# A change to a kernel

A Trainium2 kernel in Tile for eight cores. Each change is traced through the code before it is run; then its result is given, and at the end why.

## The inputs

From the reference program:

~~~python
kernel_name = 'mk_flamingo_gated_d1_seqx_r8_3b777a'
~~~

The reference program's inputs, by name, type and shape, before any split over the cores:

~~~text
x: bfloat16 [4, 256, 128]
ctx_2048: bfloat16 [4, 256, 256]
mask_BxS2_fk1: bfloat16 [4, 256]
g_xattn: bfloat16 [1]
g_ffn: bfloat16 [1]
L0_xattn_W_src: bfloat16 [256, 256]
L0_xattn_b_src: bfloat16 [256]
L0_xattn_W_tgt: bfloat16 [128, 128]
L0_xattn_b_tgt: bfloat16 [128]
L0_xattn_W_out: bfloat16 [128, 256]
L0_xattn_b_out: bfloat16 [128]
L0_ffn_router_w: bfloat16 [128, 8]
L0_ffn_router_b: bfloat16 [8]
L0_ffn_w1: bfloat16 [8, 128, 1024]
L0_ffn_b1: bfloat16 [8, 1024]
L0_ffn_w2: bfloat16 [8, 512, 128]
L0_ffn_b2: bfloat16 [8, 128]
~~~

## The kernel

This version passes the check below.

~~~python
from concourse import bass, mybir
BF = mybir.dt.bfloat16
F32 = mybir.dt.float32
I32 = mybir.dt.int32
I16 = mybir.dt.int16
U32 = mybir.dt.uint32
ALU = mybir.AluOpType
ACT = mybir.ActivationFunctionType
AX = mybir.AxisListType
def input_shard_spec():
    b = ("core_a", "core_b")
    return {
        "x": (b, "hbm", None),
        "ctx_2048": (b, None, None),
        "mask_BxS2_fk1": (b, None),
    }
def kernel(tc, ins, outs):
    nc = tc.nc
    out = outs[0]
    x, ctx, mask = ins["x"], ins["ctx_2048"], ins["mask_BxS2_fk1"]
    g_x, g_f = ins["g_xattn"], ins["g_ffn"]
    W_src, b_src = ins["L0_xattn_W_src"], ins["L0_xattn_b_src"]
    W_tgt, b_tgt = ins["L0_xattn_W_tgt"], ins["L0_xattn_b_tgt"]
    W_out, b_out = ins["L0_xattn_W_out"], ins["L0_xattn_b_out"]
    r_w, r_b = ins["L0_ffn_router_w"], ins["L0_ffn_router_b"]
    w1, b1 = ins["L0_ffn_w1"], ins["L0_ffn_b1"]
    w2, b2 = ins["L0_ffn_w2"], ins["L0_ffn_b2"]
    P = 128
    CAP, CAP_BITS = 48, 0x4240
    V, S, G, T = nc.vector, nc.scalar, nc.gpsimd, nc.tensor
    with tc.sbuf_pool(name="sb", bufs=1) as sb, tc.psum_pool(name="ps", bufs=1) as psp, tc.psum_pool(name="psw", bufs=1) as pswp, tc.manual_schedule():
        def bank(k, dt=F32):
            n = 512 if dt == F32 else 1024
            return psp.tile([P, n], dt, name=f"bank{k}", tag=f"bank{k}")
        def st(shape, dt, name):
            return sb.tile(shape, dt, name=name)
        def mm(out, lhsT, rhs, start, stop):
            T.matmul(out, lhsT=lhsT, rhs=rhs, start=start, stop=stop, skip_group_check=True)
        x_sb = st([P, P], BF, "x_sb")
        ctx_sb = st([P, 2, 256], BF, "ctx_sb")
        wsrc_sb = st([P, 2, 256], BF, "wsrc_sb")
        wtgt_sb = st([P, P], BF, "wtgt_sb")
        wout_sb = st([P, 256], BF, "wout_sb")
        mbc = st([P, 256], BF, "mbc")
        tmbc = st([P, P], BF, "tmbc")
        gg = st([P, 2], BF, "gg")
        bsrc = st([P, 256], BF, "bsrc")
        bq = st([P, 1], BF, "bq")
        bqf = st([P, 1], F32, "bqf")
        bout = st([P, P], BF, "bout")
        rb = st([P, 8], BF, "rb")
        rw = st([P, 8], BF, "rw")
        b1_sb = st([P, 1024], BF, "b1_sb")
        b2_sb = st([P, P], BF, "b2_sb")
        w1_sb = st([P, 8, 1024], BF, "w1_sb")
        w2_sb = st([P, 4, 8, P], BF, "w2_sb")
        ones = st([P, 512], BF, "ones")
        mones = st([P, P], BF, "mones")
        rones = st([P, P], BF, "rones")
        c32 = st([P, 256], BF, "c32")
        ident = st([P, P], BF, "ident")
        ident2 = st([P, P, 2], BF, "ident2")
        sel = st([P, 3, 8, CAP], BF, "sel")
        blk = st([P, 8, 64], BF, "blk")
        tri = st([P, P], BF, "tri")
        pow2 = st([P, 8], BF, "pow2")
        thr = st([P, 8], BF, "thr")
        D = st([P, 8, 64], BF, "D")
        aT = st([P, 4, 8, 64], BF, "aT")
        pm = st([P, 2], F32, "pm")
        pmi = st([P, 2], I32, "pmi")
        iota8 = st([P, 8], F32, "iota8")
        epst = st([P, 1], F32, "epst")
        mone1 = st([P, 2], F32, "mone1")
        vaug = st([P, 2, 8, 17], BF, "vaug")
        nc.scalar.preload_act_table_set("natural_log_exp_and_others")
        V.memset(ones[:], 1.0)
        V.memset(bsrc[:], 0.0)
        V.memset(bout[:], 0.0)
        V.memset(b2_sb[:], 0.0)
        V.memset(b1_sb[:].bitcast(F32), 0.0)
        nc.sync.dma_start(out=x_sb[:], in_=x[0, :, :])
        nc.scalar.dma_start(out=ctx_sb[:], in_=ctx[0, :, :].rearrange("(c p) f -> p c f", p=P))
        nc.scalar.dma_start(out=wsrc_sb[:], in_=W_src[:, :].rearrange("(c p) f -> p c f", p=P))
        nc.scalar.dma_start(out=wtgt_sb[:], in_=W_tgt[:, :])
        pid = nc.sync.partition_id()
        nc.sync.dma_start(out=tmbc[:], in_=mask[0, bass.ds((pid % 2) * P, P)].partition_broadcast(P))
        nc.sync.dma_start(out=gg[:, 0:1], in_=g_x[:].partition_broadcast(P))
        nc.sync.dma_start(out=gg[:, 1:2], in_=g_f[:].partition_broadcast(P))
        nc.sync.dma_start(out=wout_sb[:], in_=W_out[:, :])
        def w1_load(e):
            nc.sync.dma_start(out=w1_sb[:, e : e + 2, :], in_=w1[e : e + 2, :, :].rearrange("e d f -> d e f"))
        w1_load(0)
        nc.sync.dma_start(out=rw[:], in_=r_w[:, :])
        w1_load(2)
        nc.sync.dma_start(out=bout[0:1, :], in_=b_out[:].unsqueeze(0))
        nc.sync.dma_start(out=rb[:], in_=r_b[:].partition_broadcast(P))
        G.memset(ident[:], 1.0)
        G.affine_select(out=ident[:], in_=ident[:], pattern=[[-1, P]], compare_op=ALU.is_equal, fill=0.0, base=0, channel_multiplier=1)
        G.tensor_copy(ident2[:], ident[:].unsqueeze(2).to_broadcast([P, P, 2]))
        G.iota(pmi[:], pattern=[[0, 2]], base=0, channel_multiplier=1)
        G.dma_start(out=mbc[:], in_=mask[0, :].partition_broadcast(P))
        G.dma_start(out=bsrc[0:1, :], in_=b_src[:].unsqueeze(0))
        G.dma_start(out=bq[:], in_=b_tgt[:].unsqueeze(1))
        G.tensor_copy(bqf[:], bq[:])
        nc.sync.dma_start(out=b1_sb[0:8, :], in_=b1[:, :])
        nc.sync.dma_start(out=b2_sb[0:8, :], in_=b2[:, :])
        w1_load(4)
        w1_load(6)
        for c in range(4):
            nc.sync.dma_start(out=w2_sb[:, c, :, :], in_=w2[:, c * P : (c + 1) * P, :].rearrange("e p d -> p e d"))
        V.memset(epst[:], 1e-5)
        V.memset(mone1[:], -1.0)
        V.memset(mones[:], -1.0)
        V.memset(rones[:], 1.0 / P)
        V.memset(c32[:], 1.0 / 32.0)
        V.memset(vaug[:, :, :, 16:17], 1.0)
        cident = st([P, P], BF, "cident")
        V.tensor_scalar(out=cident[:], in0=ident[:], scalar1=-1.0 / P, scalar2=None, op0=ALU.add)
        warm = pswp.tile([P, 512], F32, name="warm")
        def fill(k, n=256, t=None):
            t = warm if t is None else t
            for _ in range(k):
                mm(t[:, 0:n], ones[:, 0:P], ones[:, 0:n], True, True)
        def rstd_of(mv, nm):
            ln = st([P, 1], F32, nm + "_ln")
            rs = st([P, 1], F32, nm + "_rs")
            S.activation(ln[:], mv[:, 1:2], ACT.Ln, bias=epst[:])
            S.activation(rs[:], ln[:], ACT.Exp, scale=-0.5)
            return rs
        ctxT = st([P, 2, 256], BF, "ctxT")
        wkT = st([P, 2, P], BF, "wkT")
        wvT = st([P, 2, P], BF, "wvT")
        wqT = st([P, P], BF, "wqT")
        woT = st([P, 2, P], BF, "woT")
        xnT = st([P, P], BF, "xnT")
        mb = st([P, 256], BF, "mb")
        tmx = st([P, 2, P], BF, "tmx")
        kT = st([P, 256], BF, "kT")
        qx = st([P, 2, P], BF, "qx")
        xn = st([P, P], BF, "xn")
        bs1 = st([P, 6], F32, "bs1")
        mv1 = st([P, 2], F32, "mv1")
        fill(5, 512)
        V.bn_stats(bs1[:], x_sb[:])
        V.bn_aggr(mv1[:], bs1[:])
        V.tensor_scalar(out=pmi[:], in0=pmi[:], scalar1=16, scalar2=None, op0=ALU.bitwise_and)
        V.tensor_scalar(out=pm[:, 1:2], in0=pmi[:, 1:2], scalar1=1.0 / 64.0, scalar2=None, op0=ALU.mult)
        V.tensor_scalar(out=pm[:, 0:1], in0=pm[:, 1:2], scalar1=-1.0, scalar2=0.25, op0=ALU.mult, op1=ALU.add)
        rs1 = rstd_of(mv1, "ln1")
        V.tensor_scalar(out=xn[:], in0=x_sb[:], scalar1=mv1[:, 0:1], scalar2=rs1[:], op0=ALU.subtract, op1=ALU.mult)
        def flip(k, dst_engine, dst, blocks):
            pt = bank(k, BF)
            n = len(blocks) * P
            for i, blk in enumerate(blocks):
                T.transpose(pt[:, i * P : (i + 1) * P], blk, ident[:])
            return lambda: dst_engine(dst, pt[:, 0:n])
        def masked(dst, src):
            V.tensor_tensor(out=dst, in0=src, in1=mbc[:], op=ALU.mult)
        e0 = flip(0, masked, ctxT[:, 0, :], [ctx_sb[:, c, 0:P] for c in range(2)])
        e1 = flip(1, masked, ctxT[:, 1, :], [ctx_sb[:, c, P : 2 * P] for c in range(2)])
        e2a = flip(2, S.copy, wkT[:, 0, :], [wsrc_sb[:, 0, 0:P]])
        e2b = flip(3, S.copy, wkT[:, 1, :], [wsrc_sb[:, 0, P : 2 * P]])
        e4 = flip(4, V.tensor_copy, wqT[:], [wtgt_sb[:]])
        e3 = flip(5, S.copy, xnT[:], [xn[:]])
        e0()
        e1()
        e2a()
        e2b()
        e4()
        e3()
        V.tensor_scalar(out=mb[:], in0=mbc[:], scalar1=0.0, scalar2=-1e30, op0=ALU.is_equal, op1=ALU.mult)
        for i in range(2):
            V.tensor_scalar(out=tmx[:, i, :], in0=tmbc[:], scalar1=pm[:, i : i + 1], scalar2=None, op0=ALU.mult)
        pk = bank(6)[:, 0:256]
        pq = bank(0)[:, 0:P]
        mm(pk, bsrc[:, 0:P], mbc[:], True, False)
        mm(pk, wkT[:, 0, :], ctxT[:, 0, :], False, False)
        mm(pq, wqT[:], xnT[:], True, True)
        mm(pk, wkT[:, 1, :], ctxT[:, 1, :], False, True)
        wo_raw = st([P, 256], BF, "wo_raw")
        pw = bank(5, BF)
        for fc in range(2):
            T.transpose(pw[:, fc * P : (fc + 1) * P], wsrc_sb[:, 1, fc * P : (fc + 1) * P], ident[:])
        for fc in range(2):
            T.transpose(pw[:, 256 + fc * P : 256 + (fc + 1) * P], wout_sb[:, fc * P : (fc + 1) * P], ident[:])
        mx = st([P, 6], F32, "mx")
        mx3 = st([P, 2], BF, "mx3")
        R3 = st([P, P, 2], BF, "R3")
        R = st([P, 3, 2, P], BF, "R")
        at = st([P, 4, 2, 2, P], BF, "at")
        qd = [slice(32 * j, 32 * j + 32) for j in range(4)]
        v1s = [None] * 4
        v2s = [None] * 4
        for j in range(4):
            v1s[j] = bank(1 + j)[:].rearrange("p (i s) -> p i s", i=2)
            mm(v1s[j], c32[qd[j], 0:P], mb[qd[j], :].unsqueeze(1).to_broadcast([32, 2, 256]), True, False)
        S.copy(kT[:], pk)
        eg = st([P, 2], F32, "eg")
        tg = st([P, 2], F32, "tg")
        tgh = st([P, 1], F32, "tgh")
        G.tensor_scalar(out=eg[:], in0=gg[:], scalar1=40.0, scalar2=2.0, op0=ALU.min, op1=ALU.mult)
        S.activation(eg[:], eg[:], ACT.Exp)
        for i in range(2):
            V.scalar_tensor_tensor(out=qx[:, i, :], in0=pq, scalar=bqf[:], in1=tmx[:, i, :], op0=ALU.add, op1=ALU.mult)
        xc = st([P, P], BF, "xc")
        G.tensor_scalar(out=xc[:], in0=x_sb[:], scalar1=mv1[:, 0:1], scalar2=None, op0=ALU.subtract)
        G.tensor_scalar(out=eg[:], in0=eg[:], scalar1=1.0, scalar2=None, op0=ALU.add)
        G.tensor_tensor(out=tg[:], in0=eg[:], in1=mone1[:], op=ALU.pow)
        S.copy(wvT[:].rearrange("p a b -> p (a b)"), pw[:, 0:256])
        S.copy(wo_raw[:], pw[:, 256:512])
        for i in range(2):
            for j in range(4):
                mm(v1s[j][:, i, :], qx[qd[j], i, :], kT[qd[j], :], False, True)
        rwc = st([P, 8], F32, "rwc")
        def scoreT(js):
            for j in js:
                v2s[j] = (warm if j == 3 else bank((6, 0, 5)[j]))[:].rearrange("p (c n) -> p c n", c=2)
            for c in range(2):
                for j in js:
                    mm(v2s[j][:, c, :], mb[qd[j], c * P : (c + 1) * P], c32[qd[j], :], c == 0, False)
            for c in range(2):
                for j in js:
                    mm(v2s[j][:, c, :], kT[qd[j], c * P : (c + 1) * P], qx[qd[j], :, :].rearrange("p i t -> p (i t)"), False, False)
        def rowmax(j):
            V.tensor_reduce(out=mx[:, 2 * j : 2 * j + 2] if j < 3 else mx3[:], in_=v1s[j], axis=AX.X, op=ALU.max)
            if j < 3:
                S.activation(R[:, j, 0, :], ident[:], ACT.Copy, scale=mx[:, 2 * j : 2 * j + 1])
                G.tensor_tensor(out=R[:, j, 1, :], in0=ident[:], in1=mx[:, 2 * j + 1 : 2 * j + 2].to_broadcast([P, P]), op=ALU.mult)
            else:
                V.tensor_tensor(out=R3[:], in0=ident2[:], in1=mx3[:].unsqueeze(1).to_broadcast([P, P, 2]), op=ALU.mult)
        rowmax(0)
        G.tensor_scalar(out=tg[:], in0=tg[:], scalar1=-2.0, scalar2=1.0, op0=ALU.mult, op1=ALU.add)
        rowmax(1)
        scoreT(range(4))
        def sub_exp(j):
            diag = R[:, j, :, :] if j < 3 else R3[:].rearrange("p t i -> p i t")
            for c in range(2):
                mm(v2s[j][:, c, :].rearrange("p (i t) -> p i t", i=2), mones[:], diag, False, True)
            S.activation(at[:, j, :, :, :].rearrange("p c i t -> p c (i t)"), v2s[j], ACT.Exp)
        pv = bank(1)
        for c in range(2):
            mm(pv[:, c * P : (c + 1) * P], mbc[:, c * P : (c + 1) * P], bsrc[:, P:256], c == 0, False)
        for c in range(2):
            for fc in range(2):
                mm(pv[:, c * P : (c + 1) * P], ctxT[:, fc, c * P : (c + 1) * P], wvT[:, fc, :], False, fc == 1)
        for fc in range(2):
            mm(pv[:, 256 + fc * P : 256 + (fc + 1) * P], wout_sb[:, fc * P : (fc + 1) * P], cident[:], False, True)
        sub_exp(0)
        rowmax(2)
        rowmax(3)
        px2 = bank(3)
        mm(px2[:, P : P + 8], cident[:], rw[:], True, True)
        V.tensor_copy(rwc[:], px2[:, P : P + 8])
        V.tensor_copy(vaug[:, :, :, 0:16], pv[:, 0:256].rearrange("p (c h d) -> p c h d", c=2, d=16))
        V.tensor_scalar(out=woT[:].rearrange("p a b -> p (a b)"), in0=wo_raw[:], scalar1=tg[:, 0:1], scalar2=None, op0=ALU.mult)
        boutg = st([P, P], BF, "boutg")
        boutgc = st([P, P], BF, "boutgc")
        bsum = st([P, 1], F32, "bsum")
        V.scalar_tensor_tensor(out=boutg[:], in0=bout[:], scalar=tg[:, 0:1], in1=ones[:, 0:P], op0=ALU.mult, op1=ALU.mult, accum_out=bsum[:])
        seen = st([P, 8], F32, "seen")
        G.memset(tri[:], 1.0)
        G.affine_select(out=tri[:], in_=tri[:], pattern=[[1, P]], compare_op=ALU.is_gt, fill=0.0, base=0, channel_multiplier=-1)
        G.iota(iota8[:], pattern=[[1, 8]], base=0, channel_multiplier=0, allow_small_or_imprecise_dtypes=True)
        G.iota(pow2[:].bitcast(I16), pattern=[[128, 8]], base=127 * 128, channel_multiplier=0)
        G.iota(thr[:].bitcast(I16), pattern=[[128, 8]], base=CAP_BITS, channel_multiplier=0)
        V.tensor_tensor(out=seen[:], in0=iota8[:], in1=thr[:], op=ALU.add)
        rwh = st([P, 2, 8], BF, "rwh")
        G.tensor_copy(rwh[:, 0, :], rwc[:])
        G.tensor_tensor(out=rwh[:, 1, :], in0=rwc[:], in1=rwh[:, 0, :], op=ALU.subtract)
        woTc = st([P, 2, P], BF, "woTc")
        V.tensor_scalar(out=woTc[:].rearrange("p a b -> p (a b)"), in0=pv[:, 256:512], scalar1=tg[:, 0:1], scalar2=None, op0=ALU.mult)
        G.memset(blk[:], 1.0)
        G.affine_select(out=blk[:], in_=blk[:], pattern=[[-1, 8], [0, 64]], compare_op=ALU.is_equal, fill=0.0, base=0, channel_multiplier=1)
        Mg = st([P, 8], F32, "Mg")
        M = st([P, 2, 8], BF, "M")
        def attnv(j):
            for i in range(2):
                for c in range(2):
                    mm(av[:, 2 * j + i, :], at[:, j, c, i, :], vaug[:, c, 2 * j + i, :], j == 0 and i == 0 and c == 0, c == 1)
        sub_exp(1)
        sub_exp(2)
        sub_exp(3)
        px2c = bank(4)
        mm(px2c[:, 0:P], ident[:], xc[:], True, False)
        mm(px2[:, 0:P], ident[:], x_sb[:], True, False)
        pav = bank(2)
        av = pav[:, 0:136].rearrange("p (h d) -> p h d", d=17)
        attnv(0)
        attnv(1)
        pl = bank(0)
        o = 2 * P + 4 * CAP
        lo_, po_, co_, mo_ = (slice(o + 8 * i, o + 8 * i + 8) for i in range(4))
        px2T = bank(5)
        mm(px2T[:, 0:P], x_sb[:], ident[:], True, False)
        mm(px2T[:, 0:P], boutg[:], ones[:, 0:P], False, False)
        mm(px2T[:, 0:P], woT[:, 0, :], xnT[:], False, True)
        for i in range(2):
            mm(pl[:, mo_], wout_sb[:, P : 2 * P], rwh[:, i, :], i == 0, i == 1)
        mm(px2[:, 0:P], ones[:, 0:P], boutg[:], False, False)
        mm(px2[:, 0:P], xnT[:], woT[:, 0, :], False, False)
        nc.scalar.preload_act_table_set("sqrt_and_others")
        attnv(2)
        attnv(3)
        x2T = st([P, P], F32, "x2T")
        V.tensor_scalar(out=Mg[:], in0=pl[:, mo_], scalar1=tg[:, 0:1], scalar2=None, op0=ALU.mult)
        G.tensor_copy(M[:, 0, :], Mg[:])
        G.tensor_tensor(out=M[:, 1, :], in0=Mg[:], in1=M[:, 0, :], op=ALU.subtract)
        G.iota(sel[:, 0, :, :].bitcast(I16), pattern=[[128, 8], [1, CAP]], base=134 * 128, channel_multiplier=0)
        G.tensor_scalar(out=tgh[:], in0=tg[:, 1:2], scalar1=0.5, scalar2=None, op0=ALU.mult)
        G.tensor_scalar(out=b2_sb[:], in0=b2_sb[:], scalar1=2.0, scalar2=None, op0=ALU.mult)
        G.memset(D[:, :, CAP:64], 0.0)
        identp = st([P, P], BF, "identp")
        G.memset(aT[:, :, :, CAP:64], 0.0)
        mm(px2c[:, 0:P], xnT[:], woTc[:, 0, :], False, False)
        fill(3)
        upd = st([P, 8, 16], BF, "upd")
        rc = st([P, 8], F32, "rc")
        V.reciprocal(rc[:].unsqueeze(2), av[:, :, 16:17])
        V.tensor_tensor(out=upd[:], in0=av[:, :, 0:16], in1=rc[:].unsqueeze(2).to_broadcast([P, 8, 16]), op=ALU.mult)
        updT = st([P, P], BF, "updT")
        flipped = flip(6, V.tensor_copy, updT[:], [upd[:].rearrange("p h d -> p (h d)")])
        V.scalar_tensor_tensor(out=boutgc[:], in0=bsum[:].to_broadcast([P, P]), scalar=-1.0 / P, in1=boutg[:], op0=ALU.mult, op1=ALU.add)
        V.tensor_copy(x2T[:], px2T[:, 0:P])
        flipped()
        fill(1)
        mm(px2c[:, 0:P], ones[:, 0:P], boutgc[:], False, False)
        mm(px2c[:, 0:P], updT[:], woTc[:, 1, :], False, True)
        mm(px2[:, 0:P], updT[:], woT[:, 1, :], False, True)
        for i in range(2):
            mm(pl[:, lo_], updT[:], M[:, i, :], i == 0, False)
        mm(pl[:, lo_], x2T[:], rwc[:], False, True)
        sq = st([P, P], BF, "sq")
        va = st([P, 1], F32, "va")
        sd2 = st([P, 1], F32, "sd2")
        rs2 = st([P, 1], F32, "rs2")
        S.activation(sq[:], px2c[:, 0:P], ACT.Square, scale=P**-0.5, accum_out=va[:])
        S.activation(sd2[:], va[:], ACT.Sqrt, bias=epst[:])
        x2 = st([P, P], F32, "x2")
        S.copy(x2[:], px2[:, 0:P])
        h = [bank(1), bank(5), bank(2), bank(6), bank(4), bank(3)]
        def seed(t, c, two):
            f0 = two * 512 + c * P
            mm(t[:, 0 : 8 * CAP].rearrange("p (e s) -> p e s", s=CAP), b1_sb[:, f0 : f0 + P], blk[:, :, 0:CAP], True, False)
        def yseed(y, first):
            for k in range(4):
                mm(y[k // 2][:, (k % 2) * P : (k % 2 + 1) * P], blk[:, 2 * k : 2 * k + 2, :].rearrange("p e s -> p (e s)"), b2_sb[:], k in first, False)
        y = [pl, warm]
        for q in range(2):
            for two in range(2):
                f0 = two * 512
                mm(
                    h[q][:, two * 4 * CAP : (two + 1) * 4 * CAP].rearrange("p (e s) -> p e s", s=CAP),
                    b1_sb[:, f0 : f0 + P], blk[:, 4 * q : 4 * q + 4, 0:CAP], two == 0, False,
                )
        for k in range(2, 4):
            seed(h[k], k // 2, k % 2)
        x2n = st([P, P], BF, "x2n")
        lg = st([P, 8], F32, "lg")
        V.scalar_tensor_tensor(out=lg[:], in0=rb[:], scalar=sd2[:], in1=pl[:, lo_], op0=ALU.mult, op1=ALU.add)
        V.reciprocal(rs2[:], sd2[:])
        S.activation(x2n[:], px2c[:, 0:P], ACT.Copy, scale=rs2[:])
        nc.scalar.preload_act_table_set("exp_and_others")
        x2hi = st([P, P], BF, "x2hi")
        x2lo = st([P, P], BF, "x2lo")
        G.tensor_copy(x2hi[:], x2[:])
        G.tensor_copy(identp[:].rearrange("p (g i k) -> p i g k", g=2, k=4), ident[:].rearrange("p (i g k) -> p i g k", g=2, k=4))
        G.tensor_tensor(out=x2lo[:], in0=x2[:], in1=x2hi[:], op=ALU.subtract)
        G.iota(sel[:, 1, :, :].bitcast(I16), pattern=[[128, 8], [1, CAP]], base=134 * 128 + CAP, channel_multiplier=0)
        G.memset(sel[:, 2, :, :], 0.0)
        G.iota(sel[:, 2, :, 0 : min(CAP, P - 2 * CAP)].bitcast(I16), pattern=[[128, 8], [1, min(CAP, P - 2 * CAP)]], base=134 * 128 + 2 * CAP, channel_multiplier=0)
        mm(pl[:, po_], ones[:, 0:P], pow2[:], False, False)
        yseed(y, (2,))
        m8 = st([P, 8], F32, "m8")
        i8 = st([P, 8], U32, "i8")
        V.max(m8[:], lg[:])
        V.max_index(i8[:], m8[:], lg[:])
        ohw = st([P, 8], BF, "ohw")
        V.scalar_tensor_tensor(out=ohw[:], in0=iota8[:], scalar=i8[:, 0:1], in1=pow2[:], op0=ALU.is_equal, op1=ALU.mult)
        mm(pl[:, po_], tri[:], ohw[:], False, True)
        mm(pl[:, co_], ones[:, 0:P], ohw[:], False, True)
        fill(2, 256, h[5])
        seed(h[4], 2, 0)
        seed(h[5], 2, 1)
        key8 = st([P, 8], F32, "key8")
        key = st([P, 1], F32, "key")
        V.scalar_tensor_tensor(out=key8[:], in0=iota8[:], scalar=i8[:, 0:1], in1=pl[:, po_], op0=ALU.is_equal, op1=ALU.mult, accum_out=key[:])
        xs = st([P, 8, CAP], BF, "xs")
        th = [st([P, 8 * CAP], BF, f"th{c}") for c in range(4)]
        DT = st([P, 4, P], BF, "DT")
        yb = st([P, 4, P], BF, "yb")
        cnt8 = st([1, 8], F32, "cnt8")
        over = st([1, 2], F32, "over")
        def place(p, q):
            V.tensor_scalar(out=D[:, 4 * q : 4 * q + 4, 0:CAP], in0=sel[:, p, 4 * q : 4 * q + 4, :], scalar1=key[:], scalar2=None, op0=ALU.is_equal)
        def pick(t, q, first=False):
            mm(t.rearrange("p (e s) -> p e s", s=CAP), x2n[:], D[:, 4 * q : 4 * q + 4, 0:CAP], first, True)
        def xs_of(eng, t, q):
            eng(xs[:, 4 * q : 4 * q + 4, :].rearrange("p e s -> p (e s)"), t)
        def dtr(ts, first=False):
            for k in range(4):
                mm(ts[k][:, 8 * CAP : 8 * CAP + P], D[:, 2 * k : 2 * k + 2, :].rearrange("p e s -> p (e s)"), ident[:], first, True)
        def by_piece(ap):
            return ap.rearrange("p (g i k) -> p i g k", g=2, k=4)
        def in_order(ap):
            return ap.rearrange("p (i g k) -> p i g k", g=2, k=4)
        def dt_of(ts, DT, ks=range(4)):
            for k in ks:
                S.activation(by_piece(DT[:, k, :]), in_order(ts[k][:, 8 * CAP : 8 * CAP + P]), ACT.Copy, scale=tgh[:])
        def up_half(c, t, two, es=range(8)):
            f0 = two * 512 + c * P
            for e in es:
                mm(t[:, e * CAP : (e + 1) * CAP], w1_sb[:, e, f0 : f0 + P], xs[:, e, :], False, e == 7)
        def up(c, hg, ha):
            up_half(c, hg, 1)
            up_half(c, ha, 0)
        def tanh(c, hg, es):
            cols = slice(es[0] * CAP, (es[-1] + 1) * CAP)
            S.activation(th[c][:, cols], hg[:, cols], ACT.Tanh, scale=0.5)
        def gate(c, ha, es):
            cols = slice(es[0] * CAP, (es[-1] + 1) * CAP)
            V.scalar_tensor_tensor(
                out=aT[:, c, es[0] : es[-1] + 1, 0:CAP], in0=th[c][:, cols].rearrange("p (e s) -> p e s", s=CAP), scalar=1.0,
                in1=ha[:, cols].rearrange("p (e s) -> p e s", s=CAP), op0=ALU.add, op1=ALU.mult,
            )
        def glu(c, hg, ha):
            tanh(c, hg, range(8))
            gate(c, ha, range(8))
        def down(c, y, es=(0, 5, 2, 7, 4, 1, 6, 3)):
            for e in es:
                k, r = e // 2, 64 * (e % 2)
                mm(y[k // 2][r : r + 64, (k % 2) * P : (k % 2 + 1) * P], aT[:, c, e, :], w2_sb[:, c, e, :], False, c == 3)
        def y_of(eng, y, q, yb):
            eng(yb[:, 2 * q : 2 * q + 2, :].rearrange("p k d -> p (k d)"), y[q][:, 0 : 2 * P])
        px = [t[:, 2 * P : 2 * P + 4 * CAP] for t in y]
        lo, hi = range(4), range(4, 8)
        V.scalar_tensor_tensor(out=cnt8[:], in0=pl[0:1, co_], scalar=1.0, in1=thr[0:1, :], op0=ALU.mult, op1=ALU.is_gt, accum_out=over[:, 0:1])
        for q in range(2):
            place(0, q)
        ET = mybir.EngineType
        full = nc.values_load(over[0:1, 0:1].bitcast(I32), engines=[ET.PE, ET.DVE, ET.Activation])
        for q in range(2):
            pick(px[q], q)
        dts = h[2:6]
        dtr(dts)
        xs_of(S.copy, px[0], 0)
        xs_of(V.tensor_copy, px[1], 1)
        dt_of(dts, DT, (2,))
        V.scalar_tensor_tensor(out=cnt8[:], in0=pl[0:1, co_], scalar=0.5, in1=thr[0:1, :], op0=ALU.mult, op1=ALU.is_gt, accum_out=over[:, 1:2])
        for q in range(2):
            for two in (1, 0):
                for e in range(4 * q, 4 * q + 4):
                    o = two * 4 * CAP + (e % 4) * CAP
                    mm(h[q][:, o : o + CAP], w1_sb[:, e, two * 512 : two * 512 + P], xs[:, e, :], False, e % 4 == 3)
            half = slice(q * 4 * CAP, (q + 1) * 4 * CAP)
            S.activation(th[0][:, half], h[q][:, 4 * CAP : 8 * CAP], ACT.Tanh, scale=0.5)
            V.scalar_tensor_tensor(
                out=aT[:, 0, 4 * q : 4 * q + 4, 0:CAP], in0=th[0][:, half].rearrange("p (e s) -> p e s", s=CAP), scalar=1.0,
                in1=h[q][:, 0 : 4 * CAP].rearrange("p (e s) -> p e s", s=CAP), op0=ALU.add, op1=ALU.mult,
            )
        up(1, h[3], h[2])
        glu(1, h[3], h[2])
        up(2, h[5], h[4])
        tanh(2, h[5], range(8))
        a2 = st([P, 4 * CAP], BF, "a2")
        S.copy(a2[:], h[4][:, 4 * CAP : 8 * CAP])
        t2 = th[2][:, 4 * CAP : 8 * CAP]
        V.tensor_scalar(out=t2, in0=t2, scalar1=1.0, scalar2=None, op0=ALU.add)
        gate(2, h[4], lo)
        G.tensor_tensor(out=aT[:, 2, 4:8, 0:CAP], in0=t2.rearrange("p (e s) -> p e s", s=CAP), in1=a2[:].rearrange("p (e s) -> p e s", s=CAP), op=ALU.mult)
        seed(h[0], 3, 1)
        up_half(3, h[0], 1)
        tanh(3, h[0], lo)
        tanh(3, h[0], hi)
        seed(h[1], 3, 0)
        up_half(3, h[1], 0)
        gate(3, h[1], lo)
        gate(3, h[1], hi)
        dt_of(dts, DT, (0, 1, 3))
        down(0, y)
        down(1, y)
        down(2, y, (0, 1, 2, 3))
        down(3, y, (0, 1, 2, 3))
        down(2, y, (4, 5, 6, 7))
        down(3, y, (4, 5, 6, 7))
        pz = h[0]
        mm(pz[:, 0:P], identp[:], x2hi[:], True, False)
        mm(pz[:, 0:P], identp[:], x2lo[:], False, False)
        y_of(S.copy, y, 0, yb)
        y_of(V.tensor_copy, y, 1, yb)
        for k in range(4):
            mm(pz[:, 0:P], DT[:, k, :], yb[:, k, :], False, k == 3)
        DT2 = st([P, 4, P], BF, "DT2")
        yb2 = st([P, 4, P], BF, "yb2")
        more = st([P, P], F32, "more")
        def again(p):
            for q in range(2):
                place(p, q)
                pick(h[4 + q][:, 0 : 4 * CAP], q, True)
                xs_of(V.tensor_copy, h[4 + q][:, 0 : 4 * CAP], q)
            dtr((h[4], h[5], h[1], h[2]), True)
            dt_of((h[4], h[5], h[1], h[2]), DT2)
            yseed(y, (0, 2))
            for c in range(4):
                seed(h[2], c, 1)
                seed(h[1], c, 0)
                up(c, h[2], h[1])
                glu(c, h[2], h[1])
                down(c, y)
            y_of(S.copy, y, 0, yb2)
            y_of(V.tensor_copy, y, 1, yb2)
            for k in range(4):
                mm(h[3][:, 0:P], DT2[:, k, :], yb2[:, k, :], k == 0, k == 3)
            S.copy(more[:], h[3][:, 0:P])
            V.tensor_tensor(out=pz[:, 0:P], in0=pz[:, 0:P], in1=more[:], op=ALU.add)
        with tc.If(full != 0, preferred_fallthrough_block=False):
            again(1)
            fuller = nc.values_load(over[0:1, 1:2].bitcast(I32), engines=[ET.PE, ET.DVE, ET.Activation])
            with tc.If(fuller != 0, preferred_fallthrough_block=False):
                again(2)
        fin = st([P, P], BF, "fin")
        S.copy(fin[:], pz[:, 0:P])
        every = [st([P, 4, P], BF, f"every{g}") for g in range(2)]
        with tc.collective(replica_groups=[list(range(8))], shared_outs=[e[:] for e in every], sems=2) as cc:
            for g in range(2):
                cc.remote_dma_broadcast_einops(
                    every[g][:], fin[64 * g : 64 * g + 64, :], remote_sem=cc.sems[g], repeat="R (i k) d -> S (R i) k d", sizes={"k": 4}
                )
            for g in range(2):
                cc.wait_inc(cc.sems[g], 16, acquire=[every[g][:]])
        rows = out[:, :, :].rearrange("b s d -> (b s) d").rearrange("(p g k) d -> g p (k d)", g=2, k=4)
        for g in range(2):
            nc.sync.dma_start(out=rows[g], in_=every[g][:].rearrange("p k d -> p (k d)"))
~~~

## The check

Each version is built for the chip and then run in the instruction-level simulator with its race detector on. The run must end, and the outputs must be finite and agree with the reference within bounds. A version can fail by a data race, a semaphore race, a deadlock, NaN or inf, wrong values, a read of memory that it has not written, or a refusal by the build. The simulator fills memory that was never written with NaN and refuses most reads of bytes that still belong to an earlier tile. Tile gives a tile its slot at its first write; tiles of one tag take their slots in the order in which the code first writes them, while other ready work may be reordered; a deadlock over slots is found when the kernel is built. The race detector takes semaphore waits and drains, with what follows from them, as order. Queue order serves between TensorE's matmuls and transposes, except in the row-tile case below; on another engine it does not order a compute instruction's write after an earlier compute instruction's read, whatever the distance. It also counts as data races, when nothing orders them, two engines on one PSUM bank and 32-partition quadrant, reads included; two matmuls from different row tiles of one tiling mode into one bank and quadrant; and two Pool instructions in which different Q7 cores both read or both write the same 16 partitions, the cores being counted from each operand's start partition. A wait on an engine's compute instruction covers its earlier compute instructions. Most reads of SBUF or PSUM bytes last written under another tensor's name are refused, padding included.

## Change 1, to the kernel above

~~~diff
--- before.py
+++ after.py
@@ -103,7 +103,8 @@
         G.dma_start(out=bsrc[0:1, :], in_=b_src[:].unsqueeze(0))
         G.dma_start(out=bq[:], in_=b_tgt[:].unsqueeze(1))
         G.tensor_copy(bqf[:], bq[:])
-        nc.sync.dma_start(out=b1_sb[0:8, :], in_=b1[:, :])
+        for j in range(4):
+            nc.sync.dma_start(out=b1_sb[32 * j : 32 * j + 8, :], in_=b1[:, :])
         nc.sync.dma_start(out=b2_sb[0:8, :], in_=b2[:, :])
         w1_load(4)
         w1_load(6)
@@ -270,8 +271,12 @@
         G.tensor_tensor(out=rwh[:, 1, :], in0=rwc[:], in1=rwh[:, 0, :], op=ALU.subtract)
         woTc = st([P, 2, P], BF, "woTc")
         V.tensor_scalar(out=woTc[:].rearrange("p a b -> p (a b)"), in0=pv[:, 256:512], scalar1=tg[:, 0:1], scalar2=None, op0=ALU.mult)
-        G.memset(blk[:], 1.0)
-        G.affine_select(out=blk[:], in_=blk[:], pattern=[[-1, 8], [0, 64]], compare_op=ALU.is_equal, fill=0.0, base=0, channel_multiplier=1)
+        quad = ident[:].rearrange("p (a b r) -> p a b r", a=2, b=2)
+        blk2 = st([P, 2, 8], BF, "blk2")
+        blk1 = st([P, 8], BF, "blk1")
+        G.tensor_tensor(out=blk2[:], in0=quad[:, 0, :, 0:8], in1=quad[:, 1, :, 0:8], op=ALU.add)
+        G.tensor_tensor(out=blk1[:], in0=blk2[:, 0, :], in1=blk2[:, 1, :], op=ALU.add)
+        G.tensor_copy(blk[:], blk1[:].unsqueeze(2).to_broadcast([P, 8, 64]))
         Mg = st([P, 8], F32, "Mg")
         M = st([P, 2, 8], BF, "M")
         def attnv(j):
@@ -341,7 +346,9 @@
         h = [bank(1), bank(5), bank(2), bank(6), bank(4), bank(3)]
         def seed(t, c, two):
             f0 = two * 512 + c * P
-            mm(t[:, 0 : 8 * CAP].rearrange("p (e s) -> p e s", s=CAP), b1_sb[:, f0 : f0 + P], blk[:, :, 0:CAP], True, False)
+            for j in range(4):
+                cols = t[:, 2 * j * CAP : 2 * (j + 1) * CAP].rearrange("p (e s) -> p e s", s=CAP)
+                mm(cols, b1_sb[qd[j], f0 : f0 + P], blk[qd[j], 2 * j : 2 * j + 2, 0:CAP], j == 0, False)
         def yseed(y, first):
             for k in range(4):
                 mm(y[k // 2][:, (k % 2) * P : (k % 2 + 1) * P], blk[:, 2 * k : 2 * k + 2, :].rearrange("p e s -> p (e s)"), b2_sb[:], k in first, False)
@@ -351,7 +358,7 @@
                 f0 = two * 512
                 mm(
                     h[q][:, two * 4 * CAP : (two + 1) * 4 * CAP].rearrange("p (e s) -> p e s", s=CAP),
-                    b1_sb[:, f0 : f0 + P], blk[:, 4 * q : 4 * q + 4, 0:CAP], two == 0, False,
+                    b1_sb[qd[2 * q + two], f0 : f0 + P], blk[qd[2 * q + two], 4 * q : 4 * q + 4, 0:CAP], two == 0, False,
                 )
         for k in range(2, 4):
             seed(h[k], k // 2, k % 2)
~~~

### Trace

1. Hunks in order.
 - Hunk 1: the single load `b1_sb[0:8, :]` becomes four loads into partitions 0:8, 32:40, 64:72 and 96:104 of `b1_sb`, on the sync queue.
 - Hunk 2: `blk` (`[P, 8, 64]`) is no longer built by memset and `affine_select`. It now comes from `ident` through the new tiles `blk2` (`[P, 2, 8]`) and `blk1` (`[P, 8]`), on Pool.
 - Hunk 3: `seed` turns one K=128 matmul of 384 columns into four K=32 matmuls of 96 columns each, at rows `qd[j]`, all into bank `t`.
 - Hunk 4: the seeds of `h[0]` (bank1) and `h[1]` (bank5) become K=32 matmuls at rows `qd[2 * q + two]`.

2. Hunk 1: are all bytes of `b1_sb` written before they are read? `V.memset(b1_sb[:].bitcast(F32), 0.0)` covers all 128 partitions. The four loads then write rows 32j to 32j+7. The loads write disjoint partitions, so they do not conflict among themselves. The order of load after memset is a dependency on one tile, and Tile generates it. Each load has shape `[8, 1024]` on both sides. This closes at the memset line.

3. Hunk 2, values: `quad` views `ident` column index as 64a + 32b + r. `blk2[p, b, r]` is ident[p, 32b + r] + ident[p, 64 + 32b + r], for r in 0..7. `blk1[p, r]` adds b = 0 and b = 1, so it is 1 exactly where p mod 32 equals r. At p = 0, r = 0 the terms are 1+0+0+0. At p = 35, r = 3, b = 1 and a = 0 give 1. At p = 103, r = 7, a = 1 and b = 1 give 1. At p = 20 no r matches. `blk` broadcasts this over 64 columns. All values are 0 or 1 and exact in bf16.

4. Hunk 2, legality and order: the operands are SBUF tiles, and every operand starts at partition 0, so Q7 core k works on partitions 16k to 16k+15 in each instruction. `blk1` reads what the same core wrote in `blk2`, and the copy reads what the same core wrote in `blk1`. The slices `quad[:, 0, :, 0:8]` have shape `[P, 2, 8]`, matching `blk2`. `ident` was written by Pool near the start, under its own name. The three new writes cover `blk2`, `blk1` and `blk` entirely before their first reads. The added space is 48 bytes per partition before padding, so no sum is needed.

5. Does the altered `blk` damage `yseed`, which still uses all 128 rows? It contracts `blk[:, 2 * k : 2 * k + 2, :]` with `b2_sb[:]`. Rows 32j+e for j of 1 to 3 now hold ones, but `V.memset(b2_sb[:], 0.0)` and the load of only `b2_sb[0:8, :]` leave those rows of `b2_sb` at zero. Scaling by 2.0 keeps them zero. The sums are as before.

6. Hunk 3, values, taking `seed(h[2], 1, 0)`. `h[2]` is bank2 and f0 is 128.
 - j = 0 writes columns 0:96 from rows 0:32, with start set. `blk[0:32, 0:2, 0:48]` selects rows 0 and 1, hence experts 0 and 1.
 - j = 1 writes columns 96:192 from rows 32:64 with experts 2 and 3, at rows 34 and 35, which hold b1 of experts 2 and 3.
 - j = 3 writes columns 288:384 from rows 96:128 with experts 6 and 7, at rows 102 and 103.
 The columns are disjoint, and only j = 0 carries the start flag. Executed strictly in sequence, the first clears the bank's bits and the rest overwrite their own columns, so the numbers would be right.

7. Is that sequence enforced? The stationary operand `b1_sb[qd[j], f0 : f0 + P]` has 32 rows starting at 32j and 128 columns, so the four matmuls are four row tiles of one tiling mode, at rows 0, 32, 64 and 96. The output has 128 partitions, so each writes all four quadrants of the same bank. The Trainium skill's PSUM page says that different row tiles cannot access one PSUM bank at the same time, that nothing in the hardware arbitrates, and that two TensorE writes from different row tiles into one bank and quadrant raise the collision error even at disjoint columns. Queue order between TensorE instructions does not serve here, since the check excepts row tiles.

8. Could something between the four order them? The loop body is only the slice `cols` and the `mm` call. There is no instruction of another engine whose completion the next matmul must await, because j+1 reads only `b1_sb` and `blk`, both finished before j = 0 started. The Trainium skill's TensorE page describes row tiles overlapping, with starts about 4 ns apart. So j = 0 and j = 1 in bank2 stand unordered. The same holds for every call of `seed`.

9. Hunk 4: `h[0]` is bank1. For q = 0, `two` = 0 uses rows 0:32 into columns 0:192 and `two` = 1 uses rows 32:64 into columns 192:384. Both write all 128 partitions of bank1, back to back. For q = 1, rows 64:96 and 96:128 both go to bank5. These are again different row tiles in one bank and quadrants, and with the start flag on only the first of them. This pair is issued before any `seed` call, so it is met first.

10. Contrast with the earlier row-tiled code: in `mm(v1s[j], c32[qd[j], 0:P], ...)` each j has its own bank, `bank(1 + j)`, and the later `mm(v1s[j][:, i, :], qx[qd[j], i, :], ...)` keeps the same row tile for that bank. `scoreT` likewise gives j its own bank out of 6, 0, 5 and `warm`. Within a bank, the row tile there never changes inside the mode. The changed seeds do change it, so that arrangement offers them no cover.

11. Operand legality of the new matmuls: 32 rows starting at 0, 32, 64 or 96, both operands on the same partitions, and an output of at most 192 fp32 columns inside one bank. Nothing here suggests a refusal by the build. No new wait or block removal touches slots, so a deadlock has no source.

12. Weighing: the values, the coverage of memory and the legality all hold. The fault is the pair in hunk 4, `two` = 0 against `two` = 1 in bank1 from row tiles 0 and 32, followed by the same in bank5 and in every `seed`. It exists on any schedule, since no data dependency separates the pair. The forecast is that the race detector reports a PSUM conflict between two matmuls of different row tiles.

Verdict before the run: it fails with a data race (chance of passing: 4 in 100).

### Result

The version failed with a data race.

~~~text
concourse.bass_interp.WorkerRaceCondition: Worker process crashed during simulation: 1 (exit code 1), 2 (exit code 1), 3 (exit code 1), 4 (exit code 1), 5 (exit code 1), 6 (exit code 1), 7 (exit code 1), 8 (exit code 1)
Worker 1 raised bass_rust.PsumBankConflict: PSUM bank conflict (core 0): PE WRITE(bank1_439) and the earlier PE WRITE(bank1_439) both use PSUM bank 1, partitions 0-31, and nothing orders them: the earlier instruction is PE instruction #207 and engine PE is only synchronized with PE instructions through #192. PSUM collision: two Tensor Engine matmuls from different row tiles (stationary operands at SBUF partitions 0 and 32, tiling mode 32x128) write the same PSUM bank quadrant (partitions 0-127 and 0-127) without ordering. The PE array runs different row tiles of one tiling mode concurrently; o [cut]
Prior Instruction I-445 :  PE Matmult out=[dt.float32@bank1_439_set:[[512, 128], [1, 192]]] in=[dt.bfloat16@blk_130_set:[[512, 32], [64, 4], [1, 48]], dt.bfloat16@b1_sb_119_set:[[1024, 32], [1, 128]]] start_tensor_calc=True stop_tensor_calc=False tile_size=(32, 128) tile_position=(0, 0) ldweights=False  layer=timed_kernel
Current Instruction I-446 :  PE Matmult out=[dt.float32@bank1_439_set+192:[[512, 128], [1, 192]]] in=[dt.bfloat16@blk_130_set+16384:[[512, 32], [64, 4], [1, 48]], dt.bfloat16@b1_sb_119_set+33280:[[1024, 32], [1, 128]]] start_tensor_calc=False stop_tensor_calc=False tile_size=(32, 128) tile_position=(32, 0) ldweights=False  layer=timed_kernel
Prior Instruction Traceback:
File "kernel.py", line 359, in kernel
mm(
File "kernel.py", line 38, in mm
T.matmul(out, lhsT=lhsT, rhs=rhs, start=start, stop=stop, skip_group_check=True)
~~~

## Trying a fix

Step 9 found this fault: I-445 and I-446 are `two` = 0 and `two` = 1 for q = 0, row tiles 0 and 32 of mode 32x128, both in bank 1. Steps 6 to 8 find the same slip in `seed`; each bank's seed group needs one row tile.

~~~diff
--- before.py
+++ after.py
@@ -347,7 +347,6 @@
         def seed(t, c, two):
             f0 = two * 512 + c * P
-            for j in range(4):
-                cols = t[:, 2 * j * CAP : 2 * (j + 1) * CAP].rearrange("p (e s) -> p e s", s=CAP)
-                mm(cols, b1_sb[qd[j], f0 : f0 + P], blk[qd[j], 2 * j : 2 * j + 2, 0:CAP], j == 0, False)
+            r = qd[2 * (c % 2) + two]
+            mm(t[:, 0 : 8 * CAP].rearrange("p (e s) -> p e s", s=CAP), b1_sb[r, f0 : f0 + P], blk[r, :, 0:CAP], True, False)
         def yseed(y, first):
             for k in range(4):
@@ -359,5 +358,5 @@
                 mm(
                     h[q][:, two * 4 * CAP : (two + 1) * 4 * CAP].rearrange("p (e s) -> p e s", s=CAP),
-                    b1_sb[qd[2 * q + two], f0 : f0 + P], blk[qd[2 * q + two], 4 * q : 4 * q + 4, 0:CAP], two == 0, False,
+                    b1_sb[qd[q], f0 : f0 + P], blk[qd[q], 4 * q : 4 * q + 4, 0:CAP], two == 0, False,
                 )
         for k in range(2, 4):
~~~

Each quadrant of `b1_sb` and `blk` holds all eight experts, so one K=32 matmul seeds all 384 columns, and `h[0]` and `h[1]` keep one row tile each. A bank's row tile changes only between uses, where the new start waits for another engine's read, which awaited the earlier matmuls. The switch to 128-row matmuls in one bank already passes in `sub_exp`. The remaining risk is a hidden race around the added loads or Pool steps, and it looks small. Chance of passing: 90 in 100.

The patched version passed the check.

The pass confirms that one row tile per bank's seed group is ordered, and that the values hold; the patched version was not run on a chip. It cures the fault. It gives up the four-way split inside each seed, though the first four banks seeded, `h[0]` to `h[3]`, still use four different row tiles. "keep one row tile each" holds for the first group only: `seed(h[0], 3, 1)` later takes `qd[3]`. Nor does every new start wait for another engine's read: `seed(h[5], 2, 1)` follows `fill(2, 256, h[5])` in the same bank with no read between. That is a change from 128-row to 32-row matmuls, not between row tiles of one tiling mode. No run tested either edit alone.

## Why change 1 failed

The deciding rule is that different row tiles of one tiling mode may not access one PSUM bank and quadrant at the same time. It stands in the check's text and on the Trainium skill's PSUM page, which reports error 1004 on trn2 for such TensorE pairs at 4 or more fp32 columns. Before the change, every seed used the full-height operand `b1_sb[:, f0 : f0 + P]`, so queue order between them was enough.

The trace in hindsight. Step 9 decided it, with step 7's rule.

Step 7 credits the skill's PSUM page with the row-tile collision "even at disjoint columns". The page says that of pairs of different engines. For row tiles it names only one bank and quadrant, with error 1004 at 4 or more columns and wrong sums at 1 to 2. The message supplies the disjoint case, at offsets 0 and +192.

The first run stopped before any `seed` call, so the loop of steps 7 and 8 was never reached. The build did not refuse the version, as step 11 expected. The patched version keeps the new loads and the new `blk`, so its pass bears out steps 2 to 5 on both. It does not show whether the arms that call `again` were taken. No step rested on left-out lines.

To carry over. When a TensorE contraction is split over 32-row slices, check whether matmuls with different stationary start partitions write the same PSUM bank and quadrant, even in separate columns. For row tiles of one tiling mode, give each row tile its own bank, keep one row tile for all the matmuls of a bank's group, or see that a wait or an explicit drain orders the matmuls where the row tile changes.
